# A change to a kernel

A Trainium2 kernel in raw Bass. Each change is traced through the code before it is run; then its result is given, and at the end why.

## The inputs

From the reference program:

~~~python
kernel_name = 'mk_gps_d1_gnn_r8_8b9cd9'
~~~

The reference program's inputs, by name, type and shape:

~~~text
x: float32 [6250, 512]
src: int32 [100000]
dst: int32 [100000]
L0_gnn_W_self: float32 [512, 512]
L0_gnn_W_neigh: float32 [512, 512]
L0_gnn_bias: float32 [512]
L0_gnn_gamma: float32 [512]
L0_gnn_beta: float32 [512]
L0_mix_w_qkv: float32 [1536, 512]
L0_mix_w_out: float32 [512, 512]
L0_mix_b_out: float32 [512]
L0_ffn_gate_w: float32 [8, 512]
L0_ffn_gate_b: float32 [8]
L0_ffn_sw1: float32 [2, 256, 512]
L0_ffn_sb1: float32 [2, 256]
L0_ffn_sw2: float32 [2, 512, 256]
L0_ffn_sb2: float32 [2, 512]
L0_ffn_rw1: float32 [8, 256, 512]
L0_ffn_rb1: float32 [8, 256]
L0_ffn_rw2: float32 [8, 512, 256]
L0_ffn_rb2: float32 [8, 512]
~~~

## The kernel

This version passes the check below. Parts that the changes do not touch are left out, as marked.

~~~python
from contextlib import ExitStack
import concourse.bass as bass
from concourse import mybir
ALU = mybir.AluOpType
ACT = mybir.ActivationFunctionType
AX_X = mybir.AxisListType.X
F32 = mybir.dt.float32
F16 = mybir.dt.float16
I32 = mybir.dt.int32
U32 = mybir.dt.uint32
RMAX = bass.bass_isa.ReduceOp.max
N, D = 6250, 512
E_EDGES = 100000
T = 125
NT = N // T
G = 2
NG = NT // G
GT = G * T
KC = D // 128
SLOTS = 17
SPAN = SLOTS * 128
EPAD = E_EDGES + SPAN
EP, EC = 125, E_EDGES // 125
NE, FE = 8, 256
NS = 2
FC = (NS + NE) * FE // 128
CH = 256
CAP = -(-N // CH) * CH
MINS = -(-2 * N // CH)
MAXS = 2 * N // CH + 2 * NE
T16 = T // 16 * 16
SPLIT = 9
NEWTON = 3
HID = (NS + NE) * FE
# ... lines 35 to 45 stand in the diff
    x2d = nc.dram_tensor("x2d", [NG, 128, G * D], F32).ap()
    table2 = nc.dram_tensor("table2", [NT * 128, 2 * D], F16).ap()
    x2t = nc.dram_tensor("x2t", [NG, 128, 2 * KC * GT], F16).ap()
    ffd = nc.dram_tensor("ffd", [128, OVER * FFB], F16).ap()
    slots = nc.dram_tensor("slots", [NE * CAP, 1], I32).ap()
    yd = nc.dram_tensor("yd", [MAXS * CH, D], F32).ap()
    with ExitStack() as ctx:
# ... lines 53 to 64 stand in the diff
            e_in0 e_in1 gathered_a0 gathered_a1 gathered_b0 gathered_b1 onehot0 onehot1
            deg_step ring_in0 ring_in1 agg_half0 agg_half1 agg_ps0 agg_ps1 agg_end mean_sb
            mt_ps mt_hi mt_lo h_ps h_sb h_step h_gam h_res att_ps x2_sb z_step
            tn_sb tn_hi tn_lo tt_ps tt_sb gate_ps gate_dve gate_exp pos_ps
            rows2_out x2t_out x2_out scat slots_out disp_set pos_set x2_pad cnt_ps cnt_step sched2_set
# ... lines 70 to 72 left out
        sem = {n: ctx.enter_context(nc.semaphore(n)) for n in names}
        def pair(name):
# ... lines 75 to 82 stand in the diff
        b1 = sb("b1", [128, FC], F32)
        bias_bc = sb("bias_bc", [128, D], F32)
        gamma_bc = sb("gamma_bc", [128, D], F32)
        beta_bc = sb("beta_bc", [128, D], F32)
        gateb_bc = sb("gateb_bc", [128, NE], F32)
        ident = sb("ident", [128, 128], F32)
        blk = sb("blk", [128, 128], F32)
        ones = sb("ones", [128, 1], F32)
        ones16 = sb("ones16", [128, 1], F16)
        half = sb("half", [128, 1], F32)
        tiny = sb("tiny", [128, 1], F32)
        zeros16 = sb("zeros16", [1, D], F16)
# ... lines 95 to 100 left out
        no_nodes = ohs[:, 0:2 * NE * CAP // 128].bitcast(I32)
        after = ohs[0:T, 0:2 * 3 * 2 * NT].bitcast(F32).rearrange("p (r n) -> p r n", r=3)
        row2 = ohs[0:T, 2 * 6 * NT:2 * 6 * NT + 2 * 64].bitcast(F32).rearrange("p (r n) -> p r n", r=4)
        mx = sb("mx", [128, 24], F32)
        mg = sb("mg", [128, 8], F32)
        ma = sb("ma", [128, 8], F32)
        mp = sb("mp", [128, 8], F32)
        sg = sb("sg", [128, 8], F32)
        si = sb("si", [128, 8], F32)
        sv = sb("sv", [128, 8], F32)
        S_KV, S_Q, S_H, S_W1, S_W2, S_G, S_ATT = range(7)
# ... lines 112 to 130 left out
        before = sb("before", [T, NE], F16)
# ... lines 132 to 143 left out
        ident16 = sb("ident16", [128, 128], F16)
# ... lines 145 to 147 left out
        RING = SLOTS * 2 * D // 2
        region1 = sb("region1", [128, RING], F32)
# ... lines 150 to 162 left out
        xn = [carve(region1, D, parts=T) for _ in range(2)]
        tab = [carve(region1, 2 * D, F16, T) for _ in range(2)]
        xT = carve(region1, 2 * KC * GT, F16).rearrange("p (s k n) -> p s k n", s=2, k=KC)
# ... lines 166 to 180 left out
        region2 = sb("region2", [128, 11168], F32)
        at[0] = 0
        Wkv = carve(region2, 2 * KC * 2 * D, F16).rearrange("p (s k n) -> p s k n", s=2, k=KC)
        WoutT = carve(region2, KC * D).rearrange("p (k n) -> p k n", k=KC)
        ctxT = carve(region2, KC * 128).rearrange("p (k n) -> p k n", k=KC)
        Mf = carve(region2, KC * D).rearrange("p (k n) -> p k n", k=KC)
# ... lines 187 to 193 left out
        d_i = carve(region2, EC).bitcast(I32)
        n_i = carve(region2, EC).bitcast(I32)
# ... lines 196 to 217 left out
        bank = [ctx.enter_context(nc.psum_tensor(f"bank{b}", [128, 512], F32)) for b in range(8)]
        def two(b):
            return bank[b][:, 0:2 * GT].rearrange("p (c n) -> p c n", c=2)
        def four(b):
            return bank[b][:, 0:KC * T].rearrange("p (c n) -> p c n", c=KC)
        def parts16(b, n):
            return bank[b][:, :].bitcast(F16).rearrange("p (s k n) -> p s k n", s=2, k=KC)[:, :, :, 0:n]
        def both(j):
            return slice(j * T, (j + 1) * T)
        half_ff = FFB // 2
        def w1(b, part, k, c):
            at_k = part * KC * FE + k * FE + 128 * c
            return Wff[:, b, at_k:at_k + 128]
# ... lines 231 to 251 stand in the diff
            wmm(ps, xh, wl, start=False, stop=False)
            return wmm(ps, xl, wh, start=False, stop=last)
        def past(i):
            return not isinstance(i, int) or i > 0
        def of(eng, value):
            return value if isinstance(value, int) else eng.to_reg(value)
# ... lines 258 to 294 stand in the diff
                first = sp.value_load(sched[0:1, bass.ds(t, 1)], min_val=0, max_val=E_EDGES)
                lo = sp.value_load(rounds[0:1, j, bass.ds(g, 1)], min_val=0, max_val=4000)
                hi = sp.value_load(rounds[0:1, j, bass.ds(g + 1, 1)], min_val=1, max_val=4000)
                with sp.Fori(lo, hi) as r:
                    rows = sp.to_reg(r + 1)
                    sp.wait_ge(sem["sched_set"], 1)
                    sp.wait_ge(pair("ring_in")[j], rows)
                    off = nc.s_assert_within((first + (r - lo) * SPAN) * 2, 0, 2 * E_EDGES,
                                              skip_runtime_bounds_check_because="a tile has edges / SPAN steps, rounded up")
                    sp.dma_start(ebuf[j][:], edges[bass.ds(off, 2 * SPAN)].rearrange("(p q) -> p q", p=128)).then_inc(pair("e_in")[j], 16)
# ... lines 305 to 308 left out
            sp.wait_ge(sem["xt_out"], 16 * NG)
# ... lines 310 to 314 left out
            def load_x(i):
                if past(i):
                    sp.wait_ge(sem["h_res"], 2 * i)
                rows = x[bass.ds(i * GT, GT), :].rearrange("(j p) n -> p j n", j=G)
# ... lines 319 to 404 left out
        def _(pool):
# ... lines 406 to 408 left out
            pool.affine_select(out=ident[:], in_=ident[:], compare_op=ALU.not_equal, fill=1.0, base=0,
# ... lines 410 to 418 left out
                               pattern=[[1, 128]], channel_multiplier=-1).then_inc(sem["ident_set"], 1)
            pool.iota(tok[:], [[128, 2]], base=-G * 128, channel_multiplier=1).then_inc(sem["ident_set"], 1)
# ... lines 421 to 427 stand in the diff
                    pool.tensor_tensor(rs[:, j, :], vs[:, j, :], half[0:T, :], ALU.pow).then_inc(sem["ln_rs"], 1)
                for j in range(G):
                    pool.wait_ge(sem["xn_lo"], 2 * i + j + 1)
                    pool.dma_start(table[bass.ds(i * GT + j * T, T), :], tab[j]).then_inc(pair("tab_out")[j], 16)
            def sums(i):
                for j in range(G):
                    pool.wait_ge(sem["kf"], 2 * i + j + 1)
                    pool.wait_ge(sem["ksum_add"], 2 * i + j + 1)
# ... lines 436 to 454 stand in the diff
            pool.wait_ge(sem["xt_out"], 16 * NG)
            pool.wait_ge(sem["ctx_ps"], 2 * NG + 1)
            pool.wait_ge(sem["ksum_ps"], 1)
            def gathers(g, j):
                lo = pool.value_load(rounds[0:1, j, bass.ds(g, 1)], min_val=0, max_val=4000)
                hi = pool.value_load(rounds[0:1, j, bass.ds(g + 1, 1)], min_val=1, max_val=4000)
                with pool.Fori(lo, hi) as r:
# ... lines 462 to 472 left out
                    for s in range(SPLIT, SLOTS):
                        pool.indirect_dma_start(
                            out=ring[j][:, s, :], out_offset=None, in_=table,
                            in_offset=bass.IndirectOffsetOnAxis(ap=ebuf[j][:, 2 * s:2 * s + 1].bitcast(U32), axis=0),
                        ).then_inc(pair("gathered_b")[j], 16)
            def dispatch(i):
# ... lines 479 to 481 left out
                for j in range(G):
                    for k in range(2):
                        pool.indirect_dma_start(
                            out=slots, out_offset=bass.IndirectOffsetOnAxis(ap=posi[:, j, k:k + 1].bitcast(U32), axis=0),
# ... lines 486 to 492 stand in the diff
            gathers(0, 1)
            pool.wait_ge(sem["slots_out"], 32)
# ... lines 495 to 498 left out
            with pool.Fori(2, NG - 1) as i:
# ... lines 500 to 538 left out
            def chosen_rows(i, b, used=True):
# ... lines 540 to 546 left out
                for j in range(G):
                    for k in range(2):
                        pool.indirect_dma_start(
                            out=yr[b][:, j, k, :], out_offset=None, in_=yd,
                            in_offset=bass.IndirectOffsetOnAxis(ap=yi[b][:, 2 * j + k:2 * j + k + 1].bitcast(U32), axis=0),
# ... lines 552 to 555 left out
            with pool.Fori(1, NG // 2) as m:
                for b in range(2):
                    chosen_rows(2 * m + b, b)
# ... lines 559 to 577 stand in the diff
                    act.wait_ge(sem["k_neg"], 2 * i + j + 1)
                    if past(i):
                        act.wait_ge(sem["kf"], 2 * i + j - 1)
                    act.activation(kr[j], bank[2 + j][0:T, :], ACT.Relu, scale=sv[0:T, S_KV:S_KV + 1]).then_inc(sem["k_relu"], 1)
                    act.activation(ke[j], ke[j], ACT.Exp).then_inc(sem["k_exp"], 1)
                    act.wait_ge(sem["v_ps"], 2 * i + j + 1)
                    act.wait_ge(sem["ctx_ps"], 2 * i + 1)
                    act.activation(vf[j], bank[4 + j][0:T, :], ACT.Copy, scale=sv[0:T, S_KV:S_KV + 1]).then_inc(sem["v_sb"], 1)
            def hi_t(i):
                for j in range(G):
                    act.wait_ge(sem["xt_ps"], 2 * i + j + 1)
                    if past(i):
# ... lines 590 to 605 stand in the diff
            act.wait_ge(sem["mh_done"], 1)
            def split_normalised(i):
                for j in range(G):
# ... lines 609 to 612 left out
                    act.activation(tab2[:, j, 0:D], tn[:, j, :], ACT.Copy).then_inc(sem["tn_hi"], 1)
# ... lines 614 to 693 left out
            for e in range(NE):
                lo = act.value_load(sched2[0:1, e:e + 1], min_val=2 * e, max_val=400) if e else 0
                hi = act.value_load(sched2[0:1, e + 1:e + 2], min_val=2 * e + 2, max_val=400)
# ... lines 697 to 703 left out
            def store(i, b):
                act.wait_ge(sem["d_res"], 2 * i + 2)
                rows = out[bass.ds(i * GT, GT), :].rearrange("(j p) n -> p j n", j=G)
                act.dma_start(rows[0:T16], res[b][0:T16]).then_inc(pair("d_out")[b], 16)
                act.dma_start(rows[T16:T], res[b][T16:T]).then_inc(pair("d_out")[b], 16)
            def shared(i, b):
                for e in range(NS):
# ... lines 711 to 715 left out
                    for c in range(2):
                        f = 2 * e + c
                        act.activation(geld[e][:, c, :], two(e)[:, c, :], ACT.Gelu, bias=b1[:, f:f + 1],
                                       scale=sv[:, S_W1:S_W1 + 1]).then_inc(sem["d_gelu"], 1)
# ... lines 720 to 722 left out
                    act.activation(hTd[e][:, 0], geld[e], ACT.Copy, scale=sg[:, HB:HB + 1]).then_inc(sem["d_hi"], 1)
# ... lines 724 to 728 left out
            with act.Fori(1, NG // 2) as m:
# ... lines 730 to 733 left out
        @block.tensor
# ... lines 735 to 757 stand in the diff
                        if past(i):
                            pe.wait_ge(sem[used], 2 * i + j - 1)
                        w0 = 0 if b == 2 else D
                        for k in range(KC):
                            last = three(bank[b + j][0:T, :], xT[:, 0, k, both(j)], xT[:, 1, k, both(j)],
                                         Wkv[:, 0, k, w0:w0 + D], Wkv[:, 1, k, w0:w0 + D], k == 0, k == KC - 1)
                        last.then_inc(sem[done], 1)
            def context(i):
                for j in range(G):
                    pe.wait_ge(sem["kf"], 2 * i + j + 1)
                    pe.wait_ge(sem["v_sb"], 2 * i + j + 1)
                    for p in range(KC):
                        c = slice(128 * p, 128 * p + 128)
                        last = wmm(bank[6][:, c], vf[j][:, c], kf[j][:, c], start=False, stop=False, skip_group_check=True)
                    last.then_inc(sem["ctx_ps"], 1)
            turn(0)
            keys_values(0)
            turn(1)
            context(0)
            with pe.Fori(1, NG - 1) as i:
                keys_values(i)
                turn(i + 1)
# ... lines 780 to 785 stand in the diff
            pe.wait_ge(sem["ksum_add"], 2 * NG + 1)
            for p in range(KC):
                last = wmm(bank[7][:, p:p + 1], kacc[:, 128 * p:128 * p + 128], ones[0:T, :], start=(p == 0), stop=True, skip_group_check=True)
            last.then_inc(sem["ksum_ps"], 1)
            pe.wait_ge(sem["ctx_sb"], 1)
            pe.wait_ge(sem["wout_in"], 32)
            for p in range(KC):
                wmm(bank[p][:, :], ctxT[:, p, :], WoutT[:, p, :], start=True, stop=True).then_inc(sem["m_ps"], 1)
            def aggregate(g, j):
                t = 2 * g + j
                lo = pe.value_load(rounds[0:1, j, bass.ds(g, 1)], min_val=0, max_val=4000)
                hi = pe.value_load(rounds[0:1, j, bass.ds(g + 1, 1)], min_val=1, max_val=4000)
# ... lines 798 to 801 left out
                with pe.Fori(lo, hi) as r:
# ... lines 803 to 805 left out
                    for s in range(SLOTS):
                        if s == SPLIT:
                            pe.wait_ge(pair("gathered_b")[j], (r + 1) * (16 * (SLOTS - SPLIT)))
                        for part in range(2):
                            last = wmm(bank[6][0:T, :], oh[j][:, s, :], ring[j][:, s, part * D:(part + 1) * D],
# ... lines 811 to 817 left out
            def turn_normalised(i):
                for j in range(G):
# ... lines 820 to 822 left out
                    for part in range(2):
                        for k in range(KC):
                            c = part * D + k * 128
                            last = pe.transpose(parts16(j, T)[:, part, k, :], tab2[:, j, c:c + 128], ident16[0:T, 0:T])
# ... lines 827 to 1015 left out
        def _(dve):
            tt, ts, stt = dve.tensor_tensor, dve.tensor_scalar, dve.scalar_tensor_tensor
            for t, v in ((ones, 1.0), (ones16, 1.0), (half, -0.5), (tiny, 1e-8), (zeros16, 0.0), (ones16w, 1.0), (mx, 0.0), (before, 0.0)):
                dve.memset(t[:], v).then_inc(sem["consts"], 1)
            dve.memset(no_nodes, 0).then_inc(sem["disp_set"], 1)
# ... lines 1021 to 1027 left out
            ts(eoff[:], iota_e[:], float(CAP), None, ALU.mult).then_inc(sem["disp_set"], 1)
            dve.wait_ge(sem["ident_set"], 9)
# ... lines 1030 to 1035 stand in the diff
            dve.wait_ge(sem["edge_viol"], 2)
            dve.wait_ge(sem["iota_set"], 3)
            tt(junk[0:EP, :], d_i[0:EP, :], n_i[0:EP, :], ALU.is_gt).then_inc(sem["edge_viol"], 1)
# ... lines 1039 to 1061 stand in the diff
                ts(mp[:, c0:c1].bitcast(I32), ma[:, c0:c1].bitcast(I32), 0x7F800000, None, ALU.bitwise_and).then_inc(sm, 1)
                dve.wait_ge(sm, n + 2)
                ts(sg[:, c0:c1].bitcast(I32), mp[:, c0:c1].bitcast(I32), -1.0, float((127 + 14 + 127) << 23), ALU.mult, ALU.add).then_inc(sm, 1)
# ... lines 1065 to 1083 stand in the diff
                    dve.bn_stats(st[:, j, :], src[j]).then_inc(sem["ln_step"], 1)
                for j in range(G):
# ... lines 1086 to 1089 left out
                for j in range(G):
                    dve.wait_ge(sem["ln_step"], 4 * i + 2 + j + 1)
                    ts(vs[:, j, :], mv[:, j, 1:2], EPS, XS ** -2, ALU.add, ALU.mult).then_inc(sem["ln_var"], 1)
            def normal(i, src, ready, done, f):
# ... lines 1094 to 1105 left out
                ts(rs[:].bitcast(I32), vs[:].bitcast(I32), -0.5, float(0x5F3759DF), ALU.mult, ALU.add).then_inc(done, 1)
                for n in range(NEWTON):
                    dve.wait_ge(done, base + 6 + 3 * n)
                    stt(y0[:, :, None], rs[:], -0.5, rs[:], ALU.mult, ALU.mult).then_inc(done, 1)
                    dve.wait_ge(done, base + 7 + 3 * n)
                    tt(y0[:, :, None], y0[:, :, None], vs[:], ALU.mult).then_inc(done, 1)
                    dve.wait_ge(done, base + 8 + 3 * n)
                    stt(rs[:], y0[:, :, None], 1.5, rs[:], ALU.add, ALU.mult).then_inc(done, 1)
            def rows_a(i):
                statistics(i, xa)
                for j in range(G):
# ... lines 1117 to 1124 stand in the diff
                    tt(tab[j][:, D:2 * D], xn[j], tab[j][:, 0:D], ALU.subtract).then_inc(sem["xn_lo"], 1)
            def keys(i):
                for j in range(G):
                    dve.wait_ge(sem["k_ps"], 2 * i + j + 1)
                    ts(ke[j], bank[2 + j][0:T, :], sv[0:T, S_KV:S_KV + 1], 0.0, ALU.mult, ALU.min).then_inc(sem["k_neg"], 1)
                for j in range(G):
# ... lines 1131 to 1134 left out
                    tt(kf[j], ke[j], kr[j], ALU.add).then_inc(sem["kf"], 1)
            def counts(i):
                for j in range(G):
                    if past(2 * i + j):
# ... lines 1139 to 1156 stand in the diff
            dve.tensor_copy(CS[:, 0:52], bank[5][0:1, 0:52]).then_inc(sem["edge_step"], 1)
            dve.memset(KA[:], 0.0).then_inc(sem["edge_step"], 1)
            dve.memset(KB[:], 0.0).then_inc(sem["edge_step"], 1)
            dve.wait_ge(sem["edge_step"], 3)
            dve.memset(CS[:, NT:NT + 1], float(E_EDGES)).then_inc(sem["edge_step"], 1)
            ts(U[:, 0:1], CS[:, 51:52], 1.0, None, ALU.min).then_inc(sem["edge_step"], 1)
            dve.wait_ge(sem["edge_step"], 5)
            ts(U[:, 1:2], U[:, 0:1], -1.0, 1.0, ALU.mult, ALU.add).then_inc(sem["edge_step"], 1)
            ts(U[:, 2:3], U[:, 0:1], float(E_EDGES), None, ALU.mult).then_inc(sem["edge_step"], 1)
            dve.wait_ge(sem["edge_step"], 7)
            ts(ST[:, 0:NT], CS[:, 0:NT], U[:, 1:2], None, ALU.mult).then_inc(sem["edge_step"], 1)
# ... lines 1168 to 1188 left out
            def onehots(g, j):
                t = 2 * g + j
                made_in = pair("onehot")[j]
                lo = dve.value_load(rounds[0:1, j, bass.ds(g, 1)], min_val=0, max_val=4000)
                hi = dve.value_load(rounds[0:1, j, bass.ds(g + 1, 1)], min_val=1, max_val=4000)
# ... lines 1194 to 1196 left out
                with dve.Fori(lo, hi) as r:
# ... lines 1198 to 1202 left out
                    with nc.allow_low_precision("counts of at most 17 are whole numbers in float16"):
                        tt(halves, oh[j][:, 0:8, :], oh[j][:, 8:16, :], ALU.add).then_inc(made_in, 1)
                        for n, left in enumerate((4, 2, 1)):
                            made = of(dve, 6 * r + 2 + n)
                            dve.wait_ge(sem["consts"], 1)
                            dve.wait_ge(made_in, made)
                            tt(halves[:, 0:left, :], halves[:, 0:left, :], halves[:, left:2 * left, :], ALU.add).then_inc(made_in, 1)
                        made = of(dve, 6 * r + 5)
                        dve.wait_ge(sem["consts"], 1)
                        dve.wait_ge(made_in, made)
                        tt(ohc[j][:], halves[:, 0, :], oh[j][:, SLOTS - 1, :], ALU.add).then_inc(made_in, 1)
                ts(iota_f[:], iota_f[:], float(T), None, ALU.add).then_inc(sem["iota_set"], 1)
            dve.wait_ge(sem["ctx_ps"], 2 * NG + 1)
# ... lines 1216 to 1222 stand in the diff
            dve.wait_ge(sem["ksum_sb"], 1)
            dve.reciprocal(kinv[:], ksum[:]).then_inc(sem["ksum_sb"], 1)
            dve.wait_ge(sem["ksum_sb"], 2)
            dve.wait_ge(sem["beta_set"], 1)
            for p in range(KC):
                dve.wait_ge(sem["m_ps"], p + 1)
                ts(Mf[:, p, :], bank[p][:, :], kinv[:, p:p + 1], None, ALU.mult).then_inc(sem["mf_set"], 1)
            dve.wait_ge(sem["mf_set"], KC)
            dve.tensor_reduce(mg[:, MH:MH + 1], Mf.rearrange("p k n -> p (k n)"), AX_X, ALU.max,
# ... lines 1232 to 1237 stand in the diff
            scales(MH, MH + 1, sem["mh_scale"], 0)
            ts(sv[:, S_ATT:S_ATT + 1], si[:, MH:MH + 1], 1 / QS, None, ALU.mult).then_inc(sem["mh_scale"], 1)
            dve.wait_ge(sem["mh_hi"], 1)
            stt(Mh[:, 1].rearrange("p k n -> p (k n)"), Mf.rearrange("p k n -> p (k n)"), sg[:, MH:MH + 1],
                Mh[:, 0].rearrange("p k n -> p (k n)"), ALU.mult, ALU.subtract).then_inc(sem["mh_done"], 1)
# ... lines 1243 to 1425 left out
            def low(r):
                dve.wait_ge(sem["c_hi"], r + 1)
                stt(hTc[:, 1], gelc, sg[:, HB:HB + 1], hTc[:, 0], ALU.mult, ALU.subtract).then_inc(sem["c_lo"], 1)
# ... lines 1429 to 1472 left out
def kernel(**inputs):
# ... lines 1474 to 1480 left out
    src = np.concatenate([a["src"], np.zeros(SPAN, np.int32)]).astype(np.int32)
    dst = np.concatenate([a["dst"], np.full(SPAN, N, np.int32)]).astype(np.int32)
    w1 = np.concatenate([a["L0_ffn_sw1"], a["L0_ffn_rw1"]]).reshape(HID, D)
    w2 = np.concatenate([a["L0_ffn_sw2"], a["L0_ffn_rw2"]]).transpose(0, 2, 1).reshape(HID, D)
    b1 = np.concatenate([a["L0_ffn_sb1"], a["L0_ffn_rb1"]]).reshape(FC, 128)
# ... lines 1486 to 1504 left out
    args = [nc.dram_tensor(k, v.shape, mybir.dt.from_np(v.dtype), kind="ExternalInput").ap() for k, v in arrays.items()]
    args.append(nc.dram_tensor("out", [N, D], F32, kind="ExternalOutput").ap())
# ... lines 1507 to 1509 left out
~~~

## The check

Each version is built for the chip and then run in the instruction-level simulator with its race detector on. The run must end, and the outputs must be finite and agree with the reference within bounds. A version can fail by a data race, a semaphore race, a deadlock, NaN or inf, wrong values, a read of memory that it has not written, or a refusal by the build. The simulator fills memory that was never written with NaN and refuses most reads of bytes that still belong to an earlier tile.

## Change 1, to the kernel above

~~~diff
--- before.py
+++ after.py
@@ -35,11 +35,10 @@
 EPS = 1e-5
 XS = 2048.0
 QS = 16384.0
-KVQ, SN, W1, W2, GW, HB, MH = range(7)
+KVQ, SN, GW, W1, W2, HB, MH = range(7)
 FFB = 4 * KC * FE
 HELD = 4
 OVER = NS + NE - HELD
-PIECE = OVER * FFB // (NG - 1)
 def gps_layer_kernel(nc, x, edges, dst_flat, w_kv, w_q, w_sn, w_out, w_gate, w_1, w_2, b_1, b_2, rows, gate_b, out):
     table = nc.dram_tensor("table", [N, 2 * D], F16).ap()
     xnt = nc.dram_tensor("xnt", [NG, 128, 2 * KC * GT], F16).ap()
@@ -53,12 +52,12 @@
         def sb(name, shape, dt):
             return ctx.enter_context(nc.sbuf_tensor(name, shape, dt))
         names = """
-            dst_in kvq_in sn_in ff_in0 ff_in1 small_in wout_in
+            dst_in kv_in q_in sn_in wg_in ff_in0 ff_in1 small_in wout_in
             consts iota_set ident_set
             mx_done mx_all mx_scale w_conv_hi w_conv_lo ff_out ff_back
             edge_viol edge_cnt edge_sum edge_step sched_set
             x_in0 x_in1 ln_step ln_var ln_rs ln_out
-            xn_hi xn_lo tab_out0 tab_out1 xt_ps xt_hi xt_lo xt_out
+            xn_hi xn_lo tab_out0 tab_out1 xt_ps xt_sb xt_out
             k_ps k_neg v_ps k_exp k_relu v_sb kf ksum_add ctx_ps
             ksum_ps m_ps ctx_sb ksum_sb beta_set mf_set mf_max mh_all mh_scale mh_hi mh_done
             xt_in xg_in q_ps q_neg q_exp q_relu q_phi q_u den_ps q_den q_rec q_hat q_hi q_lo
@@ -75,8 +74,9 @@
             return [sem[name + "0"], sem[name + "1"]]
         Wsn = sb("Wsn", [128, 2, 8, D], F16)
         Wq = sb("Wq", [128, 2, KC, D], F16)
-        Mh = sb("Mh", [128, 2, KC, D], F16)
-        Wff = sb("Wff", [128, NS + NE, FFB], F16)
+        blocks = sb("Wff", [128, NS + NE + 1, FFB], F16)
+        Wff = blocks[:, 0:NS + NE]
+        Mh = blocks[:, NS + NE].rearrange("p (s k n) -> p s k n", s=2, k=KC)
         over = Wff[:, HELD:].rearrange("p b n -> p (b n)")
         Wg = sb("Wg", [128, 2, KC, NE], F16)
         wgf = sb("wgf", [128, KC * NE], F32)
@@ -231,21 +231,22 @@
         def w2(b, part, c):
             at_c = half_ff + part * 2 * D + c * D
             return Wff[:, b, at_c:at_c + D]
-        waiting = [Wff[:, b].bitcast(F32) for b in range(1, NS + NE)]
-        waiting.append(region1[:, 3 * 2048:4 * 2048])
         def of_block(b):
             return NS + b if b < NE else b - NE
-        wlist = [(region1[:, 0:2 * 2048], Wkv.rearrange("p s k n -> p s (k n)"), KVQ, "kvq_in", 32),
-                 (region1[:, 2 * 2048:3 * 2048], Wq[:].rearrange("p s k n -> p s (k n)"), KVQ, "kvq_in", 32),
-                 (region2[:, 4096:8192], Wsn[:].rearrange("p s k n -> p s (k n)"), SN, "sn_in", 16)]
-        FF = len(wlist)
-        for b in range(NS + NE):
-            for grp in (W1, W2):
-                lo = (grp == W2) * half_ff
-                wlist.append((waiting[b][:, lo // 2:lo // 2 + half_ff // 2],
-                              Wff[:, b, lo:lo + half_ff].rearrange("p (s n) -> p s n", s=2), grp, f"ff_in{b // 5}", 160))
+        raw_ff = [blocks[:, b + 1].bitcast(F32).rearrange("p (h n) -> p h n", h=2) for b in range(NS + NE)]
+        first_ff = 7
+        raw_kv = blocks[:, 9:11].rearrange("p b n -> p (b n)").bitcast(F32)
+        raw_q = blocks[:, 8].bitcast(F32)
+        raw_sn = region2[:, 4096:8192]
+        wlist = [(raw_kv, Wkv.rearrange("p s k n -> p s (k n)"), KVQ),
+                 (raw_q, Wq[:].rearrange("p s k n -> p s (k n)"), KVQ),
+                 (raw_sn, Wsn[:].rearrange("p s k n -> p s (k n)"), SN),
+                 (wgf[:], Wg[:].rearrange("p s k n -> p s (k n)"), GW)]
         NW = len(wlist)
-        order = [FF, FF + 1, 0, FF + 2, FF + 3, 1, FF + 4, FF + 5, 2] + list(range(FF + 6, NW))
+        ABS0, CONV0 = 2, 13
+        def of_ff(b, h):
+            lo = h * half_ff
+            return Wff[:, b, lo:lo + half_ff].rearrange("p (s n) -> p s n", s=2)
         wmm = nc.tensor.matmul
         def three(ps, xh, xl, wh, wl, first, last):
             wmm(ps, xh, wh, start=first, stop=False)
@@ -258,37 +259,50 @@
         block = ctx.enter_context(nc.Block())
         @block.sync
         def _(sp):
-            sp.dma_start(d_i[0:EP, :], dst_flat[0:E_EDGES].rearrange("(p c) -> p c", p=EP)).then_inc(sem["dst_in"], 16)
-            sp.dma_start(n_i[0:EP, :], dst_flat[1:E_EDGES + 1].rearrange("(p c) -> p c", p=EP)).then_inc(sem["dst_in"], 16)
-            sp.dma_start(wgf[:], w_gate).then_inc(sem["small_in"], 16)
-            sp.dma_start(b1[:], b_1).then_inc(sem["small_in"], 16)
-            sp.dma_start(gateb_bc[:], gate_b.partition_broadcast(128)).then_inc(sem["small_in"], 16)
-            for r, t in enumerate((bias_bc, gamma_bc, beta_bc)):
-                sp.dma_start(t[:], rows[r:r + 1, :].partition_broadcast(128)).then_inc(sem["small_in"], 16)
-            for src, (held, _, _, loaded, _) in zip((w_kv, w_q, w_sn), wlist):
-                sp.dma_start(held, src).then_inc(sem[loaded], 16)
-            for b in range(NS + NE):
-                e = of_block(b)
-                (held1, _, _, loaded, _), (held2, _, _, _, _) = wlist[FF + 2 * b:FF + 2 * b + 2]
-                sp.dma_start(held1.rearrange("p (k n) -> p k n", k=KC),
-                             w_1.rearrange("p (k e n) -> p k e n", k=KC, e=NS + NE)[:, :, e, :]).then_inc(sem[loaded], 16)
-                sp.dma_start(held2, w_2[:, e * 2 * D:(e + 1) * 2 * D]).then_inc(sem[loaded], 16)
-            sp.wait_ge(sem["edge_viol"], 4)
-            sp.wait_ge(sem["w_conv_hi"], NW + 1)
-            sp.wait_ge(sem["w_conv_lo"], NW + 1)
-            sp.dma_start(WoutT, w_out.rearrange("p (k n) -> p k n", k=KC)).then_inc(sem["wout_in"], 16)
-            sp.dma_start(Mf[0:T, 0, :], rows[3:4, :].partition_broadcast(T)).then_inc(sem["wout_in"], 16)
             def nodes(i):
                 for j in range(G):
                     if past(i):
                         sp.wait_ge(sem["ln_out"], 2 * i + j - 1)
                     sp.dma_start(xa[j][0:T16], x[bass.ds(i * GT + j * T, T16), :]).then_inc(pair("x_in")[j], 16)
                     sp.dma_start(xa[j][T16:T], x[bass.ds(i * GT + j * T + T16, T - T16), :]).then_inc(pair("x_in")[j], 16)
+            def load_ff(b):
+                e = of_block(b)
+                loaded = sem["ff_in0"] if b < first_ff else sem["ff_in1"]
+                sp.dma_start(raw_ff[b][:, 0, :].rearrange("p (k n) -> p k n", k=KC),
+                             w_1.rearrange("p (k e n) -> p k e n", k=KC, e=NS + NE)[:, :, e, :]).then_inc(loaded, 16)
+                sp.dma_start(raw_ff[b][:, 1, :], w_2[:, e * 2 * D:(e + 1) * 2 * D]).then_inc(loaded, 16)
+            sp.dma_start(raw_kv, w_kv).then_inc(sem["kv_in"], 16)
+            sp.dma_start(raw_q, w_q).then_inc(sem["q_in"], 16)
             nodes(0)
-            with sp.Fori(1, NG) as i:
+            sp.dma_start(raw_sn, w_sn).then_inc(sem["sn_in"], 16)
+            sp.dma_start(wgf[:], w_gate).then_inc(sem["wg_in"], 16)
+            sp.dma_start(d_i[0:EP, :], dst_flat[0:E_EDGES].rearrange("(p c) -> p c", p=EP)).then_inc(sem["dst_in"], 16)
+            sp.dma_start(n_i[0:EP, :], dst_flat[1:E_EDGES + 1].rearrange("(p c) -> p c", p=EP)).then_inc(sem["dst_in"], 16)
+            for b in range(first_ff):
+                load_ff(b)
+            sp.dma_start(b1[:], b_1).then_inc(sem["small_in"], 16)
+            sp.dma_start(gateb_bc[:], gate_b.partition_broadcast(128)).then_inc(sem["small_in"], 16)
+            sp.wait_ge(sem["w_conv_hi"], 2)
+            sp.wait_ge(sem["w_conv_lo"], 2)
+            nodes(1)
+            for b in range(first_ff, NS + NE):
+                load_ff(b)
+            for r, t in enumerate((bias_bc, gamma_bc, beta_bc)):
+                sp.dma_start(t[:], rows[r:r + 1, :].partition_broadcast(128)).then_inc(sem["small_in"], 16)
+            nodes(2)
+            sp.wait_ge(sem["w_conv_hi"], NW)
+            sp.wait_ge(sem["w_conv_lo"], NW)
+            sp.dma_start(WoutT, w_out.rearrange("p (k n) -> p k n", k=KC)).then_inc(sem["wout_in"], 16)
+            sp.dma_start(Mf[0:T, 0, :], rows[3:4, :].partition_broadcast(T)).then_inc(sem["wout_in"], 16)
+            with sp.Fori(3, CONV0 + HELD + 2) as i:
                 nodes(i)
-                part = bass.ds((i - 1) * PIECE, PIECE)
+            for b in range(HELD, NS + NE):
+                nodes(CONV0 + b + 2)
+                sp.wait_ge(sem["w_conv_hi"], NW + 2 * b + 2)
+                sp.wait_ge(sem["w_conv_lo"], NW + 2 * b + 2)
+                part = slice((b - HELD) * FFB, (b - HELD + 1) * FFB)
                 sp.dma_start(ffd[:, part], over[:, part]).then_inc(sem["ff_out"], 16)
+            assert CONV0 + NS + NE + 1 == NG - 1
             def edge_steps(g, j):
                 t = 2 * g + j
                 sp.wait_ge(sem["sched_set"], 1)
@@ -421,7 +435,7 @@
             pool.wait_ge(sem["disp_set"], 1)
             pool.dma_start(slots.rearrange("(p c) o -> p (c o)", p=128), no_nodes).then_inc(sem["slots_out"], 16)
             pool.wait_ge(sem["mx_all"], 1)
-            pool.partition_all_reduce(ma[:, 0:6], mg[:, 0:6], 128, RMAX).then_inc(sem["mx_all"], 1)
+            pool.partition_all_reduce(ma[:, 0:3], mg[:, 0:3], 128, RMAX).then_inc(sem["mx_all"], 1)
             def tabs(i):
                 for j in range(G):
                     pool.wait_ge(sem["ln_var"], 2 * i + j + 1)
@@ -436,19 +450,23 @@
                     pool.tensor_tensor(kacc, kacc, kf[j], ALU.add).then_inc(sem["ksum_add"], 1)
             def xt_store(i):
                 for j in range(G):
-                    pool.wait_ge(sem["xt_lo"], 2 * i + j + 1)
+                    pool.wait_ge(sem["xt_sb"], 2 * i + j + 1)
                 pool.dma_start(xnt[bass.ds(i, 1), :, :].rearrange("a p n -> (a p) n"), xT.rearrange("p s k n -> p (s k n)")).then_inc(sem["xt_out"], 16)
-            pool.wait_ge(sem["w_conv_hi"], NW + 1)
-            pool.wait_ge(sem["w_conv_lo"], NW + 1)
-            pool.dma_start(yd[MINS * CH:MAXS * CH, :].rearrange("(p r) (h n) -> p (r h) n", p=128, h=2),
-                           no_nodes.bitcast(F32)[:, None, 0:D // 2].broadcast_to([128, (MAXS - MINS) * CH // 128 * 2, D // 2])).then_inc(sem["slots_out"], 16)
             pool.memset(kacc, 0.0).then_inc(sem["ksum_add"], 1)
             tabs(0)
             xt_store(0)
-            with pool.Fori(0, NG - 1) as i:
+            def rows_b(i):
                 tabs(i + 1)
                 sums(i)
                 xt_store(i + 1)
+            with pool.Fori(0, CONV0 - 1) as i:
+                rows_b(i)
+            pool.wait_ge(sem["mx_all"], 3)
+            pool.partition_all_reduce(ma[:, 3:6], mg[:, 3:6], 128, RMAX).then_inc(sem["mx_all"], 1)
+            pool.dma_start(yd[MINS * CH:MAXS * CH, :].rearrange("(p r) (h n) -> p (r h) n", p=128, h=2),
+                           no_nodes.bitcast(F32)[:, None, 0:D // 2].broadcast_to([128, (MAXS - MINS) * CH // 128 * 2, D // 2])).then_inc(sem["slots_out"], 16)
+            with pool.Fori(CONV0 - 1, NG - 1) as i:
+                rows_b(i)
             sums(NG - 1)
             for j in range(G):
                 pool.wait_ge(pair("tab_out")[j], 16 * NG)
@@ -486,7 +504,7 @@
                             in_=tok[:, j:j + 1], in_offset=None,
                         ).then_inc(sem["scat"], 16)
             pool.wait_ge(sem["sched_set"], 1)
-            pool.wait_ge(sem["ff_out"], 16 * (NG - 1))
+            pool.wait_ge(sem["ff_out"], 16 * OVER)
             gathers(0, 0)
             pool.wait_ge(sem["mf_max"], 1)
             pool.partition_all_reduce(ma[:, 6:7], mg[:, 6:7], 128, RMAX).then_inc(sem["mh_all"], 1)
@@ -559,19 +577,12 @@
             chosen_rows(NG - 1, 0)
         @block.scalar
         def _(act):
-            act.wait_ge(sem["mx_scale"], 5)
-            for n in order:
-                held, dst, grp, _, _ = wlist[n]
-                if n > FF + 1:
-                    act.wait_ge(sem["w_conv_hi"], order.index(n - 2) + 1)
-                    act.wait_ge(sem["w_conv_lo"], order.index(n - 2) + 1)
-                act.activation(dst[:, 0, :], held, ACT.Copy, scale=sg[:, grp:grp + 1]).then_inc(sem["w_conv_hi"], 1)
-            act.activation(Wg[:, 0].rearrange("p k n -> p (k n)"), wgf[:], ACT.Copy, scale=sg[:, GW:GW + 1]).then_inc(sem["w_conv_hi"], 1)
             def hi(i):
                 for j in range(G):
                     act.wait_ge(sem["ln_out"], 2 * i + j + 1)
                     if past(i):
                         act.wait_ge(pair("tab_out")[j], 16 * i)
+                        act.wait_ge(sem["xt_ps"], 2 * i + j - 1)
                     act.activation(tab[j][:, 0:D], xn[j], ACT.Copy).then_inc(sem["xn_hi"], 1)
             def features(i):
                 for j in range(G):
@@ -590,16 +601,29 @@
                         act.wait_ge(sem["v_ps"], 2 * i + j - 1)
                     if past(i):
                         act.wait_ge(sem["xt_out"], 16 * i)
-                    act.activation(xT[:, 0, :, both(j)], four(j), ACT.Copy).then_inc(sem["xt_hi"], 1)
-            hi(0)
-            hi_t(0)
-            hi(1)
-            features(0)
-            hi_t(1)
-            with act.Fori(1, NG - 1) as i:
+                    act.activation(xT[:, :, :, both(j)], parts16(j, T), ACT.Copy).then_inc(sem["xt_sb"], 1)
+            def rows_b(i):
                 hi(i + 1)
                 features(i)
                 hi_t(i + 1)
+            def high_ff(b):
+                if b:
+                    act.wait_ge(sem["w_conv_lo"], NW + 2 * b)
+                for h, grp in enumerate((W1, W2)):
+                    act.activation(of_ff(b, h)[:, 0, :], raw_ff[b][:, h, :], ACT.Copy, scale=sg[:, grp:grp + 1]).then_inc(sem["w_conv_hi"], 1)
+            hi(0)
+            hi_t(0)
+            act.wait_ge(sem["mx_scale"], 8)
+            for held, dst, grp in wlist:
+                act.activation(dst[:, 0, :], held, ACT.Copy, scale=sg[:, grp:grp + 1]).then_inc(sem["w_conv_hi"], 1)
+            rows_b(0)
+            with act.Fori(1, CONV0) as i:
+                rows_b(i)
+            act.wait_ge(sem["mx_scale"], 15)
+            for i in range(CONV0, CONV0 + NS + NE):
+                rows_b(i)
+                high_ff(i - CONV0)
+            rows_b(NG - 2)
             features(NG - 1)
             act.wait_ge(sem["mh_scale"], 5)
             act.activation(Mh[:, 0].rearrange("p k n -> p (k n)"), Mf.rearrange("p k n -> p (k n)"), ACT.Copy, scale=sg[:, MH:MH + 1]).then_inc(sem["mh_hi"], 1)
@@ -735,23 +759,26 @@
         def _(pe):
             pe.wait_ge(sem["consts"], 8)
             pe.wait_ge(sem["ident_set"], 6)
+            pe.wait_ge(sem["disp_set"], 4)
             wmm(bank[6][:, :], zeros16[0:1, 0:128], zeros16[0:1, :], start=True, stop=False, skip_group_check=True).then_inc(sem["ctx_ps"], 1)
-            pe.wait_ge(sem["w_conv_hi"], NW + 1)
-            pe.wait_ge(sem["w_conv_lo"], NW + 1)
+            pe.wait_ge(sem["w_conv_hi"], 1)
+            pe.wait_ge(sem["w_conv_lo"], 1)
             for name, start in (("ring_in0", 1), ("agg_half0", 1), ("agg_ps0", 1), ("ring_in1", 1), ("agg_half1", 1), ("agg_ps1", 1), ("cp_ps", 1), ("y_sb", 3), ("y_st", 16), ("rows_landed", 2)):
                 pe.nop().then_inc(sem[name], start)
             def turn(i):
                 for j in range(G):
-                    pe.wait_ge(sem["ln_out"], 2 * i + j + 1)
-                    if past(i):
-                        pe.wait_ge(sem["xt_lo"], 2 * i + j - 1)
-                    for k in range(KC):
-                        last = pe.transpose(four(j)[:, k, :], xn[j][:, k * 128:(k + 1) * 128], ident[0:T, 0:T])
+                    pe.wait_ge(sem["xn_hi"], 2 * i + j + 1)
+                    pe.wait_ge(sem["xn_lo"], 2 * i + j + 1)
+                    if past(i):
+                        pe.wait_ge(sem["xt_sb"], 2 * i + j - 1)
+                    for part in range(2):
+                        for k in range(KC):
+                            c = part * D + k * 128
+                            last = pe.transpose(parts16(j, T)[:, part, k, :], tab[j][:, c:c + 128], ident16[0:T, 0:T])
                     last.then_inc(sem["xt_ps"], 1)
             def keys_values(i):
                 for j in range(G):
-                    pe.wait_ge(sem["xt_hi"], 2 * i + j + 1)
-                    pe.wait_ge(sem["xt_lo"], 2 * i + j + 1)
+                    pe.wait_ge(sem["xt_sb"], 2 * i + j + 1)
                     if past(i):
                         pe.wait_ge(sem["k_neg"], 2 * i + j - 1)
                     for b, done, used in ((2, "k_ps", "k_relu"), (4, "v_ps", "v_sb")):
@@ -780,6 +807,8 @@
                 context(i)
             keys_values(NG - 1)
             context(NG - 1)
+            pe.wait_ge(sem["w_conv_hi"], NW + 2 * (NS + NE))
+            pe.wait_ge(sem["w_conv_lo"], NW + 2 * (NS + NE))
             pe.wait_ge(sem["edge_cnt"], NT)
             pe.wait_ge(sem["v_sb"], 2 * NG)
             wmm(bank[5][0:1, 0:52], ones[0:EP, :], cnt[0:EP, 0:52], start=True, stop=True).then_inc(sem["edge_sum"], 1)
@@ -1030,6 +1059,15 @@
             dve.tensor_copy(ident16[:], ident[:]).then_inc(sem["disp_set"], 1)
             dve.tensor_copy(tri16[:], tri[:]).then_inc(sem["disp_set"], 1)
             ts(thr[:, 0:NT + 1], iota_f[:, 0:NT + 1], float(T), None, ALU.mult).then_inc(sem["iota_set"], 1)
+            for n, loaded in enumerate(("kv_in", "q_in", "sn_in", "wg_in")):
+                dve.wait_ge(sem[loaded], 16)
+                made = mx[:, n:n + 1] if n < 3 else mg[:, GW:GW + 1]
+                dve.tensor_reduce(made, wlist[n][0], AX_X, ALU.max, apply_absolute_value=True).then_inc(sem["mx_done"], 1)
+            dve.wait_ge(sem["mx_done"], 4)
+            dve.tensor_reduce(mg[:, KVQ:KVQ + 1], mx[:, 0:2], AX_X, ALU.max).then_inc(sem["mx_done"], 1)
+            dve.tensor_copy(mg[:, SN:SN + 1], mx[:, 2:3]).then_inc(sem["mx_done"], 1)
+            dve.wait_ge(sem["mx_done"], 6)
+            dve.memset(mg[:, 7:8], 0.0).then_inc(sem["mx_all"], 1)
             dve.wait_ge(sem["dst_in"], 32)
             dve.tensor_copy(d_f[0:EP, :], d_i[0:EP, :]).then_inc(sem["edge_viol"], 1)
             dve.memset(cnt[0:EP, :], 0.0).then_inc(sem["edge_viol"], 1)
@@ -1039,23 +1077,6 @@
             dve.wait_ge(sem["edge_viol"], 3)
             dve.tensor_reduce(cnt[0:EP, 51:52], junk[0:EP, :], AX_X, ALU.add).then_inc(sem["edge_viol"], 1)
             dve.wait_ge(sem["edge_viol"], 4)
-            column = [0, 1, 2] + [FF + b + half * (NS + NE) for b in range(NS + NE) for half in range(2)]
-            for n, (held, _, _, loaded, total_in) in enumerate(wlist):
-                dve.wait_ge(sem[loaded], total_in)
-                dve.tensor_reduce(mx[:, column[n]:column[n] + 1], held, AX_X, ALU.max, apply_absolute_value=True).then_inc(sem["mx_done"], 1)
-            dve.wait_ge(sem["small_in"], 96)
-            dve.tensor_reduce(mg[:, GW:GW + 1], wgf[:], AX_X, ALU.max, apply_absolute_value=True).then_inc(sem["mx_done"], 1)
-            dve.tensor_reduce(mg[:, HB:HB + 1], b1[:], AX_X, ALU.max, apply_absolute_value=True).then_inc(sem["mx_done"], 1)
-            dve.wait_ge(sem["mx_done"], NW + 2)
-            n0 = 0
-            for grp in (KVQ, SN, W1, W2):
-                n1 = n0 + sum(w[2] == grp for w in wlist)
-                r = dve.tensor_reduce(mg[:, grp:grp + 1], mx[:, n0:n1], AX_X, ALU.max)
-                n0 = n1
-                r.then_inc(sem["mx_done"], 1)
-            dve.wait_ge(sem["mx_done"], NW + 6)
-            dve.memset(mg[:, 7:8], 0.0).then_inc(sem["mx_all"], 1)
-            dve.wait_ge(sem["mx_all"], 2)
             def scales(c0, c1, sm, n):
                 ts(ma[:, c0:c1], ma[:, c0:c1], 2.0 ** -40, None, ALU.max).then_inc(sm, 1)
                 dve.wait_ge(sm, n + 1)
@@ -1065,19 +1086,6 @@
                 dve.wait_ge(sm, n + 3)
                 ts(si[:, c0:c1].bitcast(I32), sg[:, c0:c1].bitcast(I32), -1.0, float(254 << 23), ALU.mult, ALU.add).then_inc(sm, 1)
                 dve.wait_ge(sm, n + 4)
-            stt(ma[:, HB:HB + 1], ma[:, W1:W1 + 1], 512.0, ma[:, HB:HB + 1], ALU.mult, ALU.add).then_inc(sem["mx_scale"], 1)
-            dve.wait_ge(sem["mx_scale"], 1)
-            scales(0, 6, sem["mx_scale"], 1)
-            for col, grp, f in ((S_KV, KVQ, 1 / XS), (S_Q, KVQ, 1 / (8 * XS)), (S_H, SN, 1 / XS), (S_W1, W1, 1 / XS), (S_G, GW, 1 / XS)):
-                ts(sv[:, col:col + 1], si[:, grp:grp + 1], f, None, ALU.mult).then_inc(sem["mx_scale"], 1)
-            tt(sv[:, S_W2:S_W2 + 1], si[:, W2:W2 + 1], si[:, HB:HB + 1], ALU.mult).then_inc(sem["mx_scale"], 1)
-            for step, n in enumerate(order):
-                held, dst, grp, _, _ = wlist[n]
-                dve.wait_ge(sem["w_conv_hi"], step + 1)
-                stt(dst[:, 1, :], held, sg[:, grp:grp + 1], dst[:, 0, :], ALU.mult, ALU.subtract).then_inc(sem["w_conv_lo"], 1)
-            dve.wait_ge(sem["w_conv_hi"], NW + 1)
-            stt(Wg[:, 1].rearrange("p k n -> p (k n)"), wgf[:], sg[:, GW:GW + 1], Wg[:, 0].rearrange("p k n -> p (k n)"),
-                ALU.mult, ALU.subtract).then_inc(sem["w_conv_lo"], 1)
             def statistics(i, src):
                 for j in range(G):
                     dve.wait_ge(pair("x_in")[j], 32 * (i + 1))
@@ -1117,8 +1125,6 @@
                     dve.wait_ge(sem["ln_rs"], 2 * i + j + 1)
                     if past(i):
                         dve.wait_ge(sem["xn_hi"], 2 * i + j - 1)
-                    if past(i):
-                        dve.wait_ge(sem["xt_ps"], 2 * i + j - 1)
                     ts(xn[j], xa[j], mv[:, j, 0:1], rs[:, j, :], ALU.subtract, ALU.mult).then_inc(sem["ln_out"], 1)
                 for j in range(G):
                     dve.wait_ge(sem["xn_hi"], 2 * i + j + 1)
@@ -1139,18 +1145,48 @@
                         dve.wait_ge(sem["edge_cnt"], 2 * i + j)
                     ts(junk[0:EP, :], d_f[0:EP, :], thr[0:EP, bass.ds(2 * i + j + 1, 1)], 0.0, ALU.is_lt, ALU.add,
                        accum_out=cnt[0:EP, bass.ds(2 * i + j + 1, 1)]).then_inc(sem["edge_cnt"], 1)
-            def lo_t(i):
-                for j in range(G):
-                    dve.wait_ge(sem["xt_hi"], 2 * i + j + 1)
-                    tt(xT[:, 1, :, both(j)], four(j), xT[:, 0, :, both(j)], ALU.subtract).then_inc(sem["xt_lo"], 1)
-            rows_a(0)
-            lo_t(0)
-            counts(0)
-            with dve.Fori(0, NG - 1) as i:
+            def low(n, held, dst, grp):
+                dve.wait_ge(sem["w_conv_hi"], n + 1)
+                stt(dst[:, 1, :], held, sg[:, grp:grp + 1], dst[:, 0, :], ALU.mult, ALU.subtract).then_inc(sem["w_conv_lo"], 1)
+            def rows_b(i):
                 rows_a(i + 1)
                 keys(i)
-                lo_t(i + 1)
                 counts(i + 1)
+            rows_a(0)
+            dve.wait_ge(sem["mx_all"], 2)
+            scales(0, 3, sem["mx_scale"], 0)
+            for col, grp, f in ((S_KV, KVQ, 1 / XS), (S_Q, KVQ, 1 / (8 * XS)), (S_H, SN, 1 / XS), (S_G, GW, 1 / XS)):
+                ts(sv[:, col:col + 1], si[:, grp:grp + 1], f, None, ALU.mult).then_inc(sem["mx_scale"], 1)
+            for n, (held, dst, grp) in enumerate(wlist):
+                low(n, held, dst, grp)
+            counts(0)
+            with dve.Fori(0, ABS0) as i:
+                rows_b(i)
+            dve.wait_ge(sem["small_in"], 80)
+            dve.tensor_reduce(mg[:, HB:HB + 1], b1[:], AX_X, ALU.max, apply_absolute_value=True).then_inc(sem["mx_done"], 1)
+            dve.wait_ge(sem["ff_in0"], 32 * first_ff)
+            dve.wait_ge(sem["ff_in1"], 32 * (NS + NE - first_ff))
+            of_halves = mx[:, 3:23].rearrange("p (h b) -> p h b", h=2)
+            for b in range(NS + NE):
+                rows_b(ABS0 + b)
+                dve.tensor_reduce(of_halves[:, :, b], raw_ff[b], AX_X, ALU.max, apply_absolute_value=True).then_inc(sem["mx_done"], 1)
+            dve.wait_ge(sem["mx_done"], 17)
+            for grp in (W1, W2):
+                dve.tensor_reduce(mg[:, grp:grp + 1], of_halves[:, grp - W1, :], AX_X, ALU.max).then_inc(sem["mx_done"], 1)
+            dve.wait_ge(sem["mx_done"], 19)
+            dve.memset(mg[:, 7:8], 0.0).then_inc(sem["mx_all"], 1)
+            rows_b(CONV0 - 1)
+            dve.wait_ge(sem["mx_all"], 4)
+            stt(ma[:, HB:HB + 1], ma[:, W1:W1 + 1], 512.0, ma[:, HB:HB + 1], ALU.mult, ALU.add).then_inc(sem["mx_scale"], 1)
+            dve.wait_ge(sem["mx_scale"], 9)
+            scales(3, 6, sem["mx_scale"], 9)
+            ts(sv[:, S_W1:S_W1 + 1], si[:, W1:W1 + 1], 1 / XS, None, ALU.mult).then_inc(sem["mx_scale"], 1)
+            tt(sv[:, S_W2:S_W2 + 1], si[:, W2:W2 + 1], si[:, HB:HB + 1], ALU.mult).then_inc(sem["mx_scale"], 1)
+            for b in range(NS + NE):
+                rows_b(CONV0 + b)
+                for h, grp in enumerate((W1, W2)):
+                    low(NW + 2 * b + h, raw_ff[b][:, h, :], of_ff(b, h), grp)
+            rows_b(NG - 2)
             keys(NG - 1)
             dve.wait_ge(sem["edge_sum"], 1)
             CS, ST, EN, KA, KB, U = (row[:, r, :] for r in range(6))
@@ -1216,7 +1252,7 @@
             tt(ctxT, bank[6][:, :].rearrange("p (k n) -> p k n", k=KC), blk[:, None, :].broadcast_to([128, KC, 128]),
                ALU.mult).then_inc(sem["ctx_sb"], 1)
             dve.wait_ge(sem["wout_in"], 32)
-            dve.wait_ge(sem["small_in"], 96)
+            dve.wait_ge(sem["small_in"], 80)
             tt(beta_bc[0:T, :], beta_bc[0:T, :], Mf[0:T, 0, :], ALU.add).then_inc(sem["beta_set"], 1)
             dve.wait_ge(sem["ksum_ps"], 1)
             ts(ksum[:], bank[7][:, 0:KC], 1e-30, None, ALU.max).then_inc(sem["ksum_sb"], 1)
@@ -1232,6 +1268,7 @@
                               apply_absolute_value=True).then_inc(sem["mf_max"], 1)
             dve.wait_ge(sem["disp_set"], 4)
             dve.wait_ge(sem["slots_out"], 32)
+            dve.wait_ge(sem["ff_out"], 16 * OVER)
             dve.wait_ge(sem["sched_set"], 1)
             onehots(0, 0)
             dve.wait_ge(sem["mh_all"], 1)
~~~

### Trace

1. The diff, hunk by hunk.
   - Constants: GW moves to index 2, giving W1=3, W2=4, HB=5. PIECE goes.
   - Names: kv_in, q_in and wg_in replace kvq_in. xt_sb replaces xt_hi and xt_lo.
   - Buffers: `blocks` has 11 slots. Wff is slots 0..9 and Mh is slot 10.
   - Weight list: raw_ff[b] is slot b+1, raw_kv slots 9..10, raw_q slot 8. wlist has four entries, so NW=4.
   - SP: new load order, conversion waits before the second loads, and six ff_out stores.
   - Pool: two all-reduces (columns 0:3 and 3:6), waits on xt_sb, a later yd fill, and ff_out at 16*OVER.
   - ACT: the initial conversions move below `hi(0)` and `hi_t(0)`. hi_t copies both halves. high_ff is added.
   - PE: a disp_set wait, w_conv waits lowered to 1, turn now transposes the F16 `tab`, and a late w_conv wait is added.
   - DVE: maxima and scales come in two batches, lo_t goes, lows are interleaved, small_in becomes 80, and an ff_out wait is added.

2. Space and shapes. FFB = 4*4*256 = 4096 F16, or 8192 B. The old Wff took 10 slots and Mh 2*4*512*2 = 8192 B. The new tensor of 11 slots has the same sum. raw_kv is 8192 F16, seen as 4096 F32, which matches Wkv's k*n = 4*1024. raw_q gives 2048 = 4*512. `mx[:, 3:23]` splits into h=2, b=10, and reducing raw_ff[b] of [128,2,1024] gives [128,2]. The shapes agree.

3. Does an in-place conversion destroy unread raw weights? Block b is written to slot b, which holds raw_ff[b-1]. For b=1, `act.wait_ge(sem["w_conv_lo"], NW + 2 * b)` asks for 6: four initial lows and two of block 0. For b=5 it asks for 14, and for b=9 it asks for 22. Each value means that the previous block's lows are complete. Block 0 goes to slot 0, which holds no raw data.

4. Do the second loads overwrite raw_kv or raw_q too soon? Blocks 7, 8 and 9 land in slots 8, 9 and 10. SP first waits for w_conv_hi and w_conv_lo at 2, which are the kv and q conversions in list order. The DVE maxima precede those through mx_all. The first seven loads use slots 1..7 and do not overlap them.

5. Scale counters. mx_done: 4 reduces, then 2 make 6, HB makes 7, ten blocks make 17, two groups make 19. The waits are 4, 6, 17 and 19. mx_all: DVE 1, Pool 2, DVE 3, Pool 4, with matching waits. mx_scale: 4 from scales plus 4 make 8. Later the stt makes 9, scales make 13, and two more make 15. ACT waits for 8 and 15. These numbers close.

6. Stores and row counts. OVER = 10-4 = 6, so ff_out reaches 96, which equals 16*OVER. SP covers nodes 0, 1, 2, then 3..18, then b=4..9 giving 19..24. DVE runs rows_b over 0..1, 2..11, 12, 13..22 and 23. ACT runs 0, 1..12, 13..22 and 23. small_in receives two plus three DMAs, 80 in all.

7. The F16 transpose writes `parts16(j, T)`, and each innermost run has T=125 elements with the row pitch 128. The Trainium skill's page PSUM — Partial Sum Buffer says that a 2-byte transpose writes in pairs and that an odd count zeroes the following half-word. Element 125 of each 128-pitch row is padding, so that zero lands outside the data. Each run starts at a multiple of 256 B, hence 4-byte aligned. The values stay intact.

8. Is `tab` held until PE has read it? ACT's hi(i) overwrites the high half after `act.wait_ge(sem["xt_ps"], 2 * i + j - 1)`. For i=1, j=0 that is 1, which is turn(0)'s j=0. The DVE low half follows xn_hi of the same i, so it is covered too. For i=12, j=1 the wait is 24, the matching transposes of i=11.

9. Now the start of each queue. ACT begins with `hi(0)`, which needs ln_out 1 and 2. DVE's rows_a(0) supplies those after statistics, and Pool's tabs(0) gives ln_rs. Pool reaches tabs(0) after the first all-reduce, for which DVE sets mx_all to 1. DVE then waits for xn_hi, which hi(0) supplies, so this part proceeds.

10. ACT then runs `hi_t(0)`, whose first line is `act.wait_ge(sem["xt_ps"], 2 * i + j + 1)`, here xt_ps >= 1. Who raises xt_ps? Only `last.then_inc(sem["xt_ps"], 1)` in PE's turn. Does PE reach turn(0) on its own?

11. PE's queue reads: waits on consts, ident_set and disp_set, the zero matmul on bank 6, then `pe.wait_ge(sem["w_conv_hi"], 1)` and `pe.wait_ge(sem["w_conv_lo"], 1)`, the nops, then `turn(0)`. The nop list names ring_in, agg_half, agg_ps, cp_ps, y_sb, y_st and rows_landed, and neither xt_ps nor w_conv_hi is in it. So turn(0) needs w_conv_hi >= 1.

12. Who raises w_conv_hi? On the printed lines, only ACT: the wlist loop after `act.wait_ge(sem["mx_scale"], 8)`, and high_ff. Both stand below hi_t(0). In the old order ACT converted before hi(0), and PE's full wait was harmless. In the new order ACT holds at xt_ps 0 for the value 1, and PE holds at w_conv_hi 0 for the value 1. Each increment stands behind the other engine's wait.

13. Could another engine break the cycle? DVE completes rows_a(0) and scales(0,3), then its first low waits for w_conv_hi >= 1. Pool's xt_store(0) waits for xt_sb >= 1, which comes from hi_t(0). SP stops at w_conv_hi >= 2. No queue can supply either missing increment, and no timing changes this. The page Debugging Trainium Hangs in the Trainium skill names an unsatisfiable set of semaphore waits as a usual cause of a hang.

14. Weighing. Slot reuse, counts, the transposes' padding and the tab hold all close. The printed accesses before the stop show no unordered pair. The ACT/PE cycle is certain on every schedule and is met in the first group of rows. The run is expected to stop with ACT at xt_ps 1 and PE at w_conv_hi 1, a deadlock.

Verdict before the run: it deadlocks (chance of passing: 3 in 100).

### Result

The version deadlocked.

~~~text
DeadlockException: Deadlock detected!
simulate(): machine quiescent with 17 timeline(s) still parked — deadlock:
  core 0 I-1237: parked on SemWait { wait: SyncWait { sync_type: semaphore, id: 135, ant_name: Some("xt_sb"), wait_mode: sem_ge_imm, wait_value: Some(1), wait_reg: None }, receive_overhead_ns: 8 }
  core 0 I-2370: parked on SemWait { wait: SyncWait { sync_type: semaphore, id: 134, ant_name: Some("xt_ps"), wait_mode: sem_ge_imm, wait_value: Some(1), wait_reg: None }, receive_overhead_ns: 8 }
  core 0 I-3898: parked on SemWait { wait: SyncWait { sync_type: semaphore, id: 115, ant_name: Some("w_conv_hi"), wait_mode: sem_ge_imm, wait_value: Some(1), wait_reg: None }, receive_overhead_ns: 12 }
  core 0 I-7627: parked on SemWait { wait: SyncWait { sync_type: semaphore, id: 115, ant_name: Some("w_conv_hi"), wait_mode: sem_ge_imm, wait_value: Some(1), wait_reg: None }, receive_overhead_ns: 7 }
[cut]
~~~

## Trying a fix

Step 11 found this fault: PE's `w_conv_hi` wait for 1 precedes `turn(0)`. The message shows it with ACT's `xt_ps` wait for 1, Pool's `xt_sb` wait for 1, and DVE's first `low` as the other `w_conv_hi` wait; the rest is cut. Only `keys_values(0)` needs the converted `Wkv`, so PE's waits belong before it.

~~~diff
--- before.py
+++ after.py
@@ -762,6 +762,4 @@
             pe.wait_ge(sem["disp_set"], 4)
             wmm(bank[6][:, :], zeros16[0:1, 0:128], zeros16[0:1, :], start=True, stop=False, skip_group_check=True).then_inc(sem["ctx_ps"], 1)
-            pe.wait_ge(sem["w_conv_hi"], 1)
-            pe.wait_ge(sem["w_conv_lo"], 1)
             for name, start in (("ring_in0", 1), ("agg_half0", 1), ("agg_ps0", 1), ("ring_in1", 1), ("agg_half1", 1), ("agg_ps1", 1), ("cp_ps", 1), ("y_sb", 3), ("y_st", 16), ("rows_landed", 2)):
                 pe.nop().then_inc(sem[name], start)
@@ -799,4 +797,6 @@
                     last.then_inc(sem["ctx_ps"], 1)
             turn(0)
+            pe.wait_ge(sem["w_conv_hi"], 1)
+            pe.wait_ge(sem["w_conv_lo"], 1)
             keys_values(0)
             turn(1)
~~~

`turn(0)` reads only `tab` and `ident16`, both guarded, so it raises `xt_ps` to 2 and ACT reaches the conversions. `Wkv` is entry 0, so both waits at 1 still guard its first read, and no count changes. The later order of SP, Pool, ACT and DVE closes on the printed lines. The risk is a race or an overlap in left-out carvings that the deadlock hid; that seems the smaller chance. Chance of passing: 88 in 100.

The patched version passed the check.

The run confirms that the cycle is gone and that the order it had hidden also passes; the patched version was not run on a chip. The patch cures the fault: both waits stay, at 1, before the first read of `Wkv`, and nothing of the change is given up. "Only `keys_values(0)` needs the converted `Wkv`" is too narrow: the later `keys_values` calls read it too, behind the same waits in PE's queue.

## Why change 1 failed

The rule comes from the code: an in-order queue cannot reach an increment that stands behind an unmet wait. Before the change, ACT's conversion loop stood ahead of `hi(0)` and needed nothing from PE's rows, so PE's wait for `NW + 1` was met. A chip would hang too: the Trainium skill's page Debugging Trainium Hangs lists unsatisfiable semaphore waits as a cause.

The trace in hindsight. Steps 10 to 12 decided it, and they hold. Step 13 also named the queue behind `xt_sb` and DVE's first low, which fits the message.

The `w_conv_lo` waits of 6, 14 and 22, the total of 15 for `mx_scale`, of 96 for `ff_out` and of 80 for `small_in` agree with a recount.

The patched version keeps the slot reuse, the 16-bit transposes and the split maxima unchanged, so the check accepts them together. SP's stop at `w_conv_hi` 2, claimed in step 13, is not among the uncut message lines.

To carry over. When the work that raises a semaphore is moved later on one engine's queue, list every wait for it on the other engines, and check that none stands ahead of an increment which the moved work's own queue now needs before that work, directly or through another queue.
